# A change to a kernel

A Trainium2 kernel in raw Bass. Each change is traced through the code before it is run; then its result is given, and at the end why.

## The inputs

From the reference program:

~~~python
kernel_name = 'mk_seq_preln_d1_jaxref_r4_9157f5'
~~~

The reference program's inputs, by name, type and shape:

~~~text
L0_attn_hidden_states: float32 [2, 1024, 512]
L0_attn_residual: float32 [2, 512, 512]
L0_attn_W_in: float32 [512, 2368]
L0_attn_conv_w: float32 [1280, 4]
L0_attn_conv_b: float32 [1280]
L0_attn_A_log: float32 [64]
L0_attn_D: float32 [64]
L0_attn_dt_bias: float32 [64]
L0_attn_norm_w: float32 [1024]
L0_attn_W_out: float32 [1024, 512]
L0_attn_mup_vector: float32 [2368]
L0_ffn_gate_w: float32 [1408, 512]
L0_ffn_up_w: float32 [1408, 512]
L0_ffn_down_w: float32 [512, 1408]
L0_ffn_gate_s: float32 [1408]
L0_ffn_up_s: float32 [1408]
L0_ffn_down_s: float32 [512]
~~~

## The kernel

This version passes the check below. Parts that the changes do not touch are left out, as marked.

~~~python
import concourse.bass as bass
from concourse import mybir
from contextlib import ExitStack
import numpy as np
F32 = mybir.dt.float32
F32R = mybir.dt.float32r
ACT = mybir.ActivationFunctionType
ALU = mybir.AluOpType
P = 128
BATCH, LEN, HID = 2, 1024, 512
D_SSM, STATE, HEADS, TAPS = 1024, 128, 64, 4
HEAD = D_SSM // HEADS
INTER = 1408
EPS = 1e-5
BLOCKS = LEN // P
TOK = BATCH * P
KT = HID // P
ZT = D_SSM // P
CT = ZT + 2
PT = ZT + CT + 1
COLS = PT * P
GROUPS = 8
GH = HEADS // GROUPS
POOL_TILES = 3
RING = 4
EVENTS = 10
PIECES = EVENTS + ZT // 2
DT_AT = 2 * D_SSM + 2 * STATE
AHEAD = 1
LOGN = 12
C_MUP, C_CW, C_CB, C_D, C_NW, C_DTB, C_ALOG = 0, PT, PT + 4 * CT, PT + 5 * CT, PT + 5 * CT + ZT, PT + 5 * CT + 2 * ZT, PT + 5 * CT + 2 * ZT + 1
C_N = C_ALOG + 1
MT = INTER // P
BT = 512
NB = BATCH * LEN // BT
TT = BT // P
RAW_SLOTS = 3
def log1p_coefficients():
    k = np.arange(LOGN)
    nodes = 0.5 + 0.5 * np.cos(np.pi * (2 * k + 1) / (2 * LOGN))
    cheb = np.polynomial.chebyshev.Chebyshev.fit(nodes, np.log1p(nodes) / nodes, LOGN - 1, domain=[0, 1])
    return [float(c) for c in cheb.convert(kind=np.polynomial.Polynomial, domain=[-1, 1], window=[-1, 1]).coef]
def mixer_phase(nc, x, w_in, w_out, packed, decay_dram, x1_dram):
    with ExitStack() as ctx:
        def sb(name, shape, dt=F32):
            return ctx.enter_context(nc.sbuf_tensor(name, shape, dt))
        def sem(name):
            return ctx.enter_context(nc.semaphore(name))
# ... lines 49 to 56 left out
        xn_hi, xn_lo = sb("xn_hi", [P, KT, TOK], F32R), sb("xn_lo", [P, KT, TOK], F32R)
# ... lines 58 to 79 left out
        def pb(name, banks=1):
            return ctx.enter_context(nc.psum_tensor(name, [P, 512 * banks], F32))
# ... lines 82 to 91 left out
        hi_made, lo_made = sem("hi_made"), sem("lo_made")
# ... lines 93 to 129 left out
        def by_k(t, k):
            return t.rearrange("p (k n) -> p k n", k=k)
# ... lines 132 to 135 left out
        LANDED_X, EARLY, LANDED_XRES = 6, EVENTS + 1, EVENTS + 2
        def piece(n):
            if n < EVENTS:
                tiles = event_tiles(n)
                cols = slice(tiles[0] * P, (tiles[-1] + 1) * P)
                return win_hi[:, :, cols], win_lo[:, :, cols], by_k(landing[n], KT)
            k = slice(2 * (n - EVENTS), 2 * (n - EVENTS) + 2)
            return wout_hi[:, k, :], wout_lo[:, k, :], by_k(landing[n], 2)
        CONV_RUNS = [[ZT, ZT + 1], list(range(POOL_TILES)), list(range(POOL_TILES, ZT))]
        CONV_ORDER = [m for run in CONV_RUNS for m in run]
        TAP_AT = {mk: n for n, mk in enumerate((m, k) for run in (0, 2) for k in range(1, TAPS) for m in CONV_RUNS[run])}
        N_TAPS = len(TAP_AT)
        eye1 = eye[:, 0, :]
        flat = "p g t -> p (g t)"
        SLOT_USES = GROUPS // RING
        POOL_MIXES = (GROUPS - 3, GROUPS - 1)
        POOL_BLOCK = sum(POOL_MIXES)
        DVE_BLOCK = BATCH * GROUPS - POOL_BLOCK
        def col(at):
            return consts[:, at:at + 1]
# ... lines 156 to 172 left out
            def store_decay(j):
                sp.wait_ge(decay_cut, j + 1)
                sp.dma_start(decay_dram[bass.ds(j, 1), :, :, :].rearrange("a b h t -> (a b h) t"), decay[:]).then_inc(decay_out, 16)
# ... lines 176 to 187 left out
            def body(i, first, last):
                if not last:
                    sp.wait_ge(xn_turned, 2 * i + 2)
                    sp.dma_start(xin[:], x_by_block[bass.ds(i + 1, 1)].rearrange("a p b h -> (a p) b h")).then_inc(x_in, 16)
                for g in range(RING, GROUPS):
                    load_decays(i, 0, g)
                load_res(i, 0, first)
                for g in range(RING):
                    load_decays(i, 1, g)
                for g in range(RING, GROUPS):
                    load_decays(i, 1, g)
                load_res(i, 1, first)
                if not last:
                    store_decay(i + 1)
                    sp.wait_ge(decay_out, 16 * i + 32)
                    for g in range(RING):
                        load_decays(i + 1, 0, g)
# ... lines 205 to 225 left out
            def norm_scale(j):
                pool.wait_ge(moments_made, 2 * j + 2)
                pool.tensor_tensor(spread[:], moments[:, :, 1], eps[:], ALU.add).then_inc(eps_added, 1)
                pool.wait_ge(eps_added, j + 1)
                pool.tensor_tensor(rstd[:], spread[:], minus_half[:], ALU.pow).then_inc(rstd_made, 1)
# ... lines 231 to 248 left out
            def mix(i, b, g):
                c = 2 * i + b
                slot = ring[:, g % RING, :, :]
                pool.wait_ge(end_kept, GROUPS * c + g + 1)
                pool.wait_ge(tok_kept, c + 1)
                pool.tensor_tensor(slot, slot, tok_cb[b].unsqueeze(1).to_broadcast([P, GH, P]),
                                   ALU.mult).then_inc(mixed_pool, 1)
# ... lines 256 to 261 left out
            def fold_squares(c):
                pool.wait_ge(squared, c + 1)
                half = ZT // 2
                pool.tensor_tensor(gated[:, 0:half, :], gated[:, 0:half, :], gated[:, half:, :], ALU.add).then_inc(sq_folded, 1)
# ... lines 266 to 270 left out
            def body(i, first, last):
                for b in range(BATCH):
                    prev = 2 * i + b - 1
                    opening = first and b == 0
                    for g in range(RING):
                        mix(i, b, g)
                        if g == 1 and b == 0 and not last:
                            norm_scale(i + 1)
                    if not last:
                        fade_state(i, b)
                    if not opening:
                        fold_squares(prev)
                    for g in range(RING, GROUPS):
                        if g < POOL_MIXES[b]:
                            mix(i, b, g)
                        if b == 1 and g < RING + TAPS - 1 and not last:
                            add_taps(i + 1, g - RING + 1)
                        if g == (RING if b == 0 else RING + 2) and not opening:
                            rms_scale(prev, 1 - b)
# ... lines 290 to 296 left out
        def _(act):
            act.wait_ge(consts_in, 16)
            act.activation(neg_a[:], col(C_ALOG), ACT.Exp).then_inc(a_made, 1)
            def weight_hi(n):
                act.wait_ge(raw_in[n], 32 if n == 0 else 16)
                hi, lo, raw = piece(n)
                if n < EVENTS:
                    act.activation(hi, raw, ACT.Copy).then_inc(hi_made, 1)
                    return
                for k in range(2):
                    made = act.activation(hi[:, k, :], raw[:, k, :], ACT.Copy, scale=col(C_NW + 2 * (n - EVENTS) + k))
                made.then_inc(hi_made, 1)
            def norm_hi(j, b):
                act.wait_ge(xn_turned, 2 * j + b + 1)
                act.activation(xn_hi[:, :, b * P:(b + 1) * P], ps_proj[b][:].rearrange("p (k t) -> p k t", k=KT),
                               ACT.Copy).then_inc(xn_hi_made, 1)
            def evacuate(j, e):
                act.wait_ge(projected, EVENTS * j + e + 1)
                if e == 0:
                    act.wait_ge(dt_made, j)
                    for made, part, f in ((dt_abs, dt_e, ACT.Abs), (evacuated, dt_v, ACT.Relu)):
                        for b in range(BATCH):
                            r = slice(b * HEADS, (b + 1) * HEADS)
                            last = act.activation(part[r, :], ps_proj[0][r, b * P:(b + 1) * P], f,
                                                  bias=consts[r, C_DTB:C_DTB + 1], scale=consts[r, C_MUP + PT - 1:C_MUP + PT])
                        last.then_inc(made, 1)
                    act.wait_ge(dt_abs, j + 1)
                    act.activation(dt_e[:], dt_e[:], ACT.Exp, scale=-1.0).then_inc(dt_exp, 1)
                    return
                if e == 1:
                    act.wait_ge(halo_kept, j)
                if e == 6:
                    act.wait_ge(gate_made, 2 * j)
                for half, m in enumerate(event_tiles(e)):
                    src = ps_proj[e % 2][:, half * TOK:(half + 1) * TOK].rearrange("p (b t) -> p b t", b=BATCH)
                    if m < ZT:
                        made = act.activation(sz[:, m, :, :], src, ACT.Silu, scale=col(C_MUP + m))
                    else:
                        made = act.activation(cin[:, m - ZT, :, TAPS - 1:], src, ACT.Copy, scale=col(C_MUP + m))
                made.then_inc(evacuated, 1)
            def make_decay(j):
                act.wait_ge(dt_made, j + 1)
                act.wait_ge(decay_out, 16 * j)
                act.activation(decay[:], dt_run[:, 0, :], ACT.Exp, scale=neg_a[:]).then_inc(decay_made, 1)
# ... lines 341 to 373 left out
            def keep_whole(i):
                act.wait_ge(whole_made, i + 1)
                act.wait_ge(state_faded, 2 * i)
                act.activation(whole[:].rearrange("p b h -> p (b h)"), ps_whole, ACT.Copy).then_inc(whole_kept, 1)
            def make_skip(i, b):
                act.wait_ge(conv_made, CT * (i + 1))
                act.wait_ge(y_made, 2 * i + b)
                for m in range(ZT):
                    made = act.activation(skip[:, m, :], cx[:, m, b, :], ACT.Copy, scale=col(C_D + m))
                made.then_inc(skip_made, 1)
# ... lines 384 to 387 left out
            def square(c):
                act.wait_ge(g_split, c + 1)
                act.activation(gated[:], gated[:], ACT.Square).then_inc(squared, 1)
            def mean_square(c, b):
                act.wait_ge(ss_made, c + 1)
                act.wait_ge(rs_made, c)
                act.activation(gvar[:, b:b + 1], ps_ss, ACT.Copy, scale=1.0 / D_SSM).then_inc(gvar_made, 1)
            def store_x1(i, b, c):
                act.wait_ge(x1_made, c + 1)
                act.dma_start(x1_by_block[bass.ds(i, 1), :, b, :].rearrange("a p h -> (a p) h"),
                              xres[:, b, :]).then_inc(x1_out[b], 16)
            def body(i, first, last):
                c = 2 * i
                keep_tok(i, 0)
                if not first:
                    gate_hi(c - 1)
                evacuate(i, 6)
                if not first:
                    make_skip(i, 0)
                evacuate(i, 7)
                if not first:
                    square(c - 1)
                    store_x1(i - 1, 0, c - 2)
                keep_whole(i)
                evacuate(i, 8)
                evacuate(i, 9)
                if not last:
                    norm_hi(i + 1, 0)
                    norm_hi(i + 1, 1)
                if not first:
                    mean_square(c - 1, 1)
                else:
                    for n in range(EARLY, PIECES):
                        weight_hi(n)
                    act.wait_ge(lo_made, PIECES)
                    make_skip(i, 0)
                if not last:
                    evacuate(i + 1, 0)
                keep_tok(i, 1)
                gate_hi(c)
                if not last:
                    evacuate(i + 1, 1)
                make_skip(i, 1)
                square(c)
                if not first:
                    store_x1(i - 1, 1, c - 1)
                if not last:
                    evacuate(i + 1, 2)
                    first_taps(i + 1, 0)
                    make_decay(i + 1)
                    evacuate(i + 1, 3)
                    first_taps(i + 1, 1)
                    scale_taps(i + 1, 1)
                    evacuate(i + 1, 4)
                    scale_taps(i + 1, 2)
                    evacuate(i + 1, 5)
                    first_taps(i + 1, 2)
                    scale_taps(i + 1, 3)
                mean_square(c, 0)
                if not last:
                    for run in range(3):
                        conv_silu(i + 1, run)
                    keep_halo(i + 1)
# ... lines 451 to 479 left out
            keep_halo(0)
            act.wait_ge(lo_made, EVENTS)
            body(0, True, False)
            with act.Fori(1, BLOCKS - 1) as i:
# ... lines 484 to 494 left out
        def _(dve):
            def weight_lo(n):
                dve.wait_ge(hi_made, n + 1)
                hi, lo, raw = piece(n)
                if n < EVENTS:
                    dve.tensor_tensor(lo, raw, hi, ALU.subtract).then_inc(lo_made, 1)
                    return
                for k in range(2):
                    made = dve.scalar_tensor_tensor(lo[:, k, :], raw[:, k, :], col(C_NW + 2 * (n - EVENTS) + k),
                                                    hi[:, k, :], ALU.mult, ALU.subtract)
                made.then_inc(lo_made, 1)
            def norm_stats(j):
                dve.wait_ge(x_in, 16 * j + 16)
# ... lines 508 to 513 left out
            def normalise(j):
                dve.wait_ge(rstd_made, j + 1)
                for b in range(BATCH):
                    dve.tensor_scalar(xin[:, b, :], xin[:, b, :], moments[:, b, 0:1], rstd[:, b:b + 1],
                                      ALU.subtract, ALU.mult).then_inc(xn_made, 1)
            def norm_lo(j, b):
                dve.wait_ge(xn_hi_made, 2 * j + b + 1)
                t = slice(b * P, (b + 1) * P)
                dve.tensor_tensor(xn_lo[:, :, t], ps_proj[b][:].rearrange("p (k t) -> p k t", k=KT), xn_hi[:, :, t],
                                  ALU.subtract).then_inc(xn_split, 1)
            def softplus(j, opening=False):
                dve.wait_ge(dt_exp, j + 1)
                dve.tensor_scalar(dt_p[:], dt_e[:], log_c[-1], None, ALU.mult).then_inc(soft_step, 1)
                for n, c in enumerate(reversed(log_c[:-1])):
                    dve.wait_ge(soft_step, LOGN * j + n + 1)
                    dve.scalar_tensor_tensor(dt_p[:], dt_p[:], c, dt_e[:], ALU.add, ALU.mult).then_inc(soft_step, 1)
                dve.wait_ge(soft_step, LOGN * (j + 1))
                if not opening:
                    dve.wait_ge(tok_turned, 2 * j - 1)
                dve.tensor_tensor(dt_run[:, 0, :], dt_v[:], dt_p[:], ALU.add).then_inc(dt_made, 1)
# ... lines 534 to 549 left out
            PAIR = HEADS // 2
            def xpad_half(odd):
                at = odd * 3 * HEAD
                return by_pair[:, :, at:at + HEAD]
            def pick(by_head, odd):
                v = by_head.rearrange("p (q o) -> p q o", o=2)[:, :, odd:odd + 1]
                return v.to_broadcast([P, PAIR, HEAD])
            def by_head_half(t, odd):
                return t.rearrange("p (q o d) -> p q o d", o=2, d=HEAD)[:, :, odd, :]
            def make_xpad(i, b):
                c = 2 * i + b
                dve.wait_ge(x_turned, c + 1)
                dve.wait_ge(tok_kept, c + 1)
                dve.wait_ge(ring_free, GROUPS * c)
                for odd in range(2):
                    dve.tensor_tensor(xpad_half(odd), by_head_half(ps_x[:], odd), pick(tok_dt[b], odd),
# ... lines 566 to 572 left out
            def scan(i, b, g):
                dve.wait_ge(ring_in[g % RING], 16 * (SLOT_USES * (2 * i + b) + g // RING + 1))
                slot = ring[:, g % RING, :, :].rearrange(flat)
                dve.tensor_tensor_scan(slot, slot, eye[:].rearrange(flat), 0.0, ALU.mult, ALU.add).then_inc(scanned, 1)
            def keep_end(i, b, g):
                dve.wait_ge(scanned, GROUPS * (2 * i + b) + g + 1)
                dve.tensor_copy(to_end[:, g * GH:(g + 1) * GH], ring[:, g % RING, :, P - 1]).then_inc(end_kept, 1)
            def mix(i, b, g):
                c = 2 * i + b
                slot = ring[:, g % RING, :, :]
                dve.wait_ge(end_kept, GROUPS * c + g + 1)
                dve.tensor_tensor(slot, slot, tok_cb[b].unsqueeze(1).to_broadcast([P, GH, P]),
                                  ALU.mult).then_inc(mixed, 1)
            def make_xw(i, b):
                c = 2 * i + b
                dve.wait_ge(end_kept, GROUPS * (c + 1))
                dve.wait_ge(carry_added, c + 1)
                for odd in range(2):
                    dve.tensor_tensor(by_head_half(rows[:], odd), xpad_half(odd), pick(to_end[:], odd),
                                      ALU.mult).then_inc(xw_made, 1)
# ... lines 593 to 596 left out
            def make_y(c):
                dve.wait_ge(ring_free, GROUPS * (c + 1))
                dve.wait_ge(skip_made, c + 1)
                dve.wait_ge(ss_made, c)
                dve.tensor_tensor(gated[:].rearrange("p m t -> p (m t)"), skip[:].rearrange("p m t -> p (m t)"), ps_y[:],
                                  ALU.add).then_inc(y_made, 1)
            def gate(i, b, c):
                dve.wait_ge(y_made, c + 1)
                dve.wait_ge(evacuated, EVENTS * i + EVENTS)
                dve.tensor_tensor(gated[:], gated[:], sz[:, :, b, :], ALU.mult).then_inc(gate_made, 1)
            def gate_lo(c):
                dve.wait_ge(g_hi_made, c + 1)
                dve.tensor_tensor(g_lo[:], gated[:], g_hi[:], ALU.subtract).then_inc(g_split, 1)
            def make_x1(i, b, c):
                dve.wait_ge(out_made, c + 1)
                dve.wait_ge(rs_made, c + 1)
                dve.wait_ge(xres_in[b], 16 * i + 16)
                dve.scalar_tensor_tensor(xres[:, b, :], ps_out[:], rs[:, b:b + 1], xres[:, b, :],
                                         ALU.mult, ALU.add).then_inc(x1_made, 1)
            def scan_keep(i, b, g):
                scan(i, b, g)
                keep_end(i, b, g)
            def turn_over(i, b, first, last):
                opening = first and b == 0
                prev = 2 * i + b - 1
                scan_keep(i, b, 0)
                if not opening:
                    make_y(prev)
                    if not (last and b == 1):
                        update_state(prev, 1 - b)
                    gate(i if b else i - 1, 1 - b, prev)
                make_xpad(i, b)
                scan_keep(i, b, 1)
                scale_carry(i, b)
                if b == 0 and not last:
                    norm_stats(i + 1)
                if not first:
                    make_x1(i - 1, b, prev - 1)
                if not opening:
                    gate_lo(prev)
                scan_keep(i, b, 2)
                scan_keep(i, b, 3)
            def body(i, first, last):
                turn_over(i, 0, first, last)
                if not last:
                    normalise(i + 1)
                for g in range(RING, GROUPS):
                    scan_keep(i, 0, g)
                if not last:
                    norm_lo(i + 1, 0)
                    norm_lo(i + 1, 1)
                for g in range(POOL_MIXES[0], GROUPS):
                    mix(i, 0, g)
                make_xw(i, 0)
                if first:
                    for n in range(EARLY, PIECES):
                        weight_lo(n)
                turn_over(i, 1, first, last)
                if not last:
                    softplus(i + 1)
                scan_keep(i, 1, 4)
                if not last:
                    conv_taps(i + 1, 0)
                    run_decay(i + 1)
                for g in range(5, GROUPS):
                    scan_keep(i, 1, g)
                if not last:
                    conv_taps(i + 1, 2)
                for g in range(POOL_MIXES[1], GROUPS):
                    mix(i, 1, g)
                if not last:
                    make_xw(i, 1)
# ... lines 669 to 697 left out
        def _(pe):
# ... lines 699 to 721 left out
            def turn_tok(i, b, opening=False):
# ... lines 723 to 731 left out
                else:
                    pe.wait_ge(whole_kept, i + 1)
                pe.matmul(ps_tok[:, P:2 * P], cx[:, ZT, b, :], cx[:, ZT + 1, b, :], start=True, stop=True).then_inc(tok_turned, 1)
            def turn_x(i, b, updated):
                pe.wait_ge(conv_made, CT * (i + 1))
# ... lines 737 to 749 left out
            def whole_decay(i):
                pe.wait_ge(tok_kept, 2 * i + 1)
                pe.matmul(ps_whole, last_row[:], tok[:, 3 * P:4 * P], start=True, stop=True).then_inc(whole_made, 1)
            def add_carry(i, b):
                c = 2 * i + b
# ... lines 755 to 760 left out
            def group(i, b, g):
# ... lines 762 to 764 left out
                else:
                    pe.wait_ge(mixed, DVE_BLOCK * i + b * (GROUPS - POOL_MIXES[0]) + g - POOL_MIXES[b] + 1)
                for q in range(2):
                    for pair in range(GH // 2):
# ... lines 769 to 778 left out
            def project_out(c):
                pe.wait_ge(g_split, c + 1)
                pe.wait_ge(x1_made, c)
                if isinstance(c, int) and c == 0:
                    pe.wait_ge(lo_made, PIECES)
                for k in range(ZT):
                    pe.matmul(ps_out[:], g_hi[:, k, :], wout_hi[:, k, :], start=(k == 0), stop=False)
# ... lines 786 to 795 left out
            def body(i, first, last):
                c = 2 * i
                turn_tok(i, 0, first)
                if not first:
                    update(c - 1, 1)
                project(i, 6, [0])
                turn_x(i, 0, True)
                project(i, 6, [1])
                carry(i, 0)
                whole_decay(i)
                project(i, 7, [0])
                add_carry(i, 0)
                group(i, 0, 0)
                project(i, 7, [1])
                group(i, 0, 1)
                project(i, 8)
                group(i, 0, 2)
                project(i, 9)
                group(i, 0, 3)
                if not last:
                    turn_xn(i + 1, 0)
                    turn_xn(i + 1, 1)
                if not first:
                    project_out(c - 1)
                    sum_squares(c - 1, i, c + 1)
                group(i, 0, 4)
                group(i, 0, 5)
                if not last:
                    project(i + 1, 0)
                group(i, 0, 6)
                group(i, 0, 7)
                turn_tok(i, 1)
                if not last:
                    update(c, 0)
                    project(i + 1, 1, [0])
                turn_x(i, 1, not last)
                if not last:
                    project(i + 1, 1, [1])
                carry(i, 1)
                if not last:
                    project(i + 1, 2, [0])
                add_carry(i, 1)
                group(i, 1, 0)
                if not last:
                    project(i + 1, 2, [1])
                group(i, 1, 1)
                if not last:
                    project(i + 1, 3)
                group(i, 1, 2)
                if not last:
                    project(i + 1, 4)
                group(i, 1, 3)
                if not last:
                    project(i + 1, 5)
                sum_squares(c, i, c + 2)
                group(i, 1, 4)
                project_out(c)
                for g in range(5, GROUPS):
                    group(i, 1, g)
# ... lines 855 to 857 left out
            for e in range(6):
                pe.wait_ge(lo_made, e + 1)
                project(0, e)
            pe.wait_ge(filled, 2)
            pe.wait_ge(lo_made, EVENTS)
            body(0, True, False)
            with pe.Fori(1, BLOCKS - 1) as i:
# ... lines 865 to 869 left out
def mlp_phase(nc, x1_dram, gate_w, up_w, down_w, packed, down_s, out):
    with ExitStack() as ctx:
        def sb(name, shape, dt=F32):
            return ctx.enter_context(nc.sbuf_tensor(name, shape, dt))
        def sem(name):
            return ctx.enter_context(nc.semaphore(name))
        up = {"gate": (sb("wg_hi", [P, KT, INTER], F32R), sb("wg_lo", [P, KT, INTER], F32R)),
              "up": (sb("wu_hi", [P, KT, INTER], F32R), sb("wu_lo", [P, KT, INTER], F32R))}
        wd_hi, wd_lo = sb("wd_hi", [P, MT, HID], F32R), sb("wd_lo", [P, MT, HID], F32R)
        h_hi, h_lo = sb("h_hi", [P, MT, BT], F32R), sb("h_lo", [P, MT, BT], F32R)
        xn_hi, xn_lo = sb("x1n_hi", [P, KT, BT], F32R), sb("x1n_lo", [P, KT, BT], F32R)
        xin = sb("x1_in_sb", [P, TT, HID])
        res = sb("res", [P, 2, HID])
        silu_g, hidden = sb("silu_g", [P, 2, BT]), sb("hidden", [P, 2, BT])
        raw = sb("raw", [P, RAW_SLOTS, BT])
        scale_d = sb("scale_d", [P, HID])
        scales = sb("scales", [P, 2 * MT])
        eye = sb("eye2", [P, P])
        minus_half, eps = sb("minus_half2", [P, TT]), sb("eps2", [P, TT])
        stats, moments = sb("stats2", [P, TT, 6]), sb("moments2", [P, TT, 2])
        spread, rstd = sb("spread2", [P, TT]), sb("rstd2", [P, TT])
        pb = [ctx.enter_context(nc.psum_tensor(f"pb{n}", [P, BT], F32)) for n in range(8)]
        ps_g, ps_u, ps_t, ps_o = pb[0:2], pb[2:4], pb[4:6], pb[6:8]
        raw_in = [sem(f"wraw_in{n}") for n in range(RAW_SLOTS)]
        hi_made, lo_made = sem("whi_made"), sem("wlo_made")
        scales_in, x_in, res_in, stored = sem("scales_in"), sem("x1_in"), [sem("res_in0"), sem("res_in1")], [sem("stored0"), sem("stored1")]
        zeroed, filled = sem("zeroed2"), sem("filled2")
        stats_made, stats_seen, moments_made, eps_added, rstd_made = sem("stats2_made"), sem("stats2_seen"), sem("moments2_made"), sem("eps2_added"), sem("rstd2_made")
        xn_made, turned, xhi_made, split = sem("x1n_made"), sem("x1n_turned"), sem("x1n_hi_made"), sem("x1n_split")
        gu_made, silu_made, hidden_made, hhi_made, h_split = sem("gu_made"), sem("silu_made"), sem("hidden_made"), sem("hhi_made"), sem("h_split")
        down_made, down_scaled, out_ready = sem("down_made"), sem("down_scaled"), sem("out_ready")
        tokens = x1_dram.rearrange("b l h -> (b l) h")
# ... lines 902 to 904 left out
        down_t = down_w.rearrange("(m p) n -> p m n", p=P)
        pieces = [("gate", 0), ("up", 0), ("gate", 1), ("up", 1)]
        ahead = len(pieces)
        with_tile = []
        for m in range(MT):
            more = [("gate", m + 2), ("up", m + 2)] if m + 2 < MT else []
            with_tile.append(range(len(pieces), len(pieces) + len(more) + 1))
            pieces += more + [("down", m)]
        def piece(n, part):
            kind, m = pieces[n]
            r = raw[:, n % RAW_SLOTS, :]
            if kind == "down":
                return (wd_hi, wd_lo)[part][:, m, :], r
            return up[kind][part][:, :, m * P:(m + 1) * P], r.rearrange("p (k n) -> p k n", k=KT)
        def t_cols(t):
            return slice(t * P, (t + 1) * P)
        block = ctx.enter_context(nc.Block())
        @block.sync
        def _(sp):
            def load_x(j):
                sp.dma_start(xin[:], x_by_block[bass.ds(j, 1)].rearrange("a p t h -> (a p) t h")).then_inc(x_in, 16)
            for free in stored:
                sp.sem_inc(free, AHEAD)
            load_x(0)
            sp.dma_start(scales[:], packed).then_inc(scales_in, 16)
            sp.dma_start(scale_d[:], down_s.to_broadcast([P, HID])).then_inc(scales_in, 16)
            for n, (kind, m) in enumerate(pieces):
                if n == 2 * ahead:
                    sp.wait_ge(turned, TT)
                    load_x(1)
                if n >= RAW_SLOTS:
                    sp.wait_ge(lo_made, n - RAW_SLOTS + 1)
                src = down_t[:, m, :] if kind == "down" else (gate_t if kind == "gate" else up_t)[:, :, m * P:(m + 1) * P]
                sp.dma_start(piece(n, 0)[1], src).then_inc(raw_in[n % RAW_SLOTS], 16)
            def body(j, first, last):
                for t in range(TT):
                    if t == 1 and not (first or last):
                        sp.wait_ge(turned, TT * j + TT)
                        load_x(j + 1)
                    sp.wait_ge(stored[t % 2], AHEAD + 16 * (2 * j + t // 2))
                    sp.dma_start(res[:, t % 2, :], x_by_block[bass.ds(j, 1), :, t, :].rearrange("a p h -> (a p) h")).then_inc(res_in[t % 2], 16)
                    if t >= 1:
                        store(j, t - 1)
                store(j, TT - 1)
            def store(j, t):
                sp.wait_ge(out_ready, AHEAD + TT * j + t + 1)
                sp.dma_start(out_by_block[bass.ds(j, 1), :, t, :].rearrange("a p h -> (a p) h"), res[:, t % 2, :]).then_inc(stored[t % 2], 16)
            body(0, True, False)
            with sp.Fori(1, NB - 1) as j:
                body(j, False, False)
            body(NB - 1, False, True)
            for n in range(2):
                sp.wait_ge(stored[n], AHEAD + 16 * 2 * NB)
        @block.gpsimd
        def _(pool):
            pool.sem_inc(out_ready, AHEAD)
            pool.memset(minus_half[:], -0.5).then_inc(zeroed, 1)
            pool.memset(eps[:], EPS).then_inc(zeroed, 1)
            pool.memset(eye[:], 0.0).then_inc(zeroed, 1)
            pool.wait_ge(zeroed, 3)
            pool.affine_select(out=eye[:], in_=eye[:], compare_op=ALU.not_equal, fill=1.0, base=0,
                               pattern=[[-1, P]], channel_multiplier=1).then_inc(filled, 1)
            def norm_scale(j):
                pool.wait_ge(moments_made, TT * j + TT)
                pool.tensor_tensor(spread[:], moments[:, :, 1], eps[:], ALU.add).then_inc(eps_added, 1)
                pool.wait_ge(eps_added, j + 1)
                pool.tensor_tensor(rstd[:], spread[:], minus_half[:], ALU.pow).then_inc(rstd_made, 1)
            def body(j, last):
                if not last:
                    norm_scale(j + 1)
                for t in range(TT):
                    pool.wait_ge(down_scaled, AHEAD + TT * j + t + 1)
                    pool.wait_ge(res_in[t % 2], 16 * (2 * j + t // 2 + 1))
                    pool.tensor_tensor(res[:, t % 2, :], res[:, t % 2, :], hidden[:, t % 2, :], ALU.add).then_inc(out_ready, 1)
            norm_scale(0)
            with pool.Fori(0, NB - 1) as j:
                body(j, False)
            body(NB - 1, True)
        @block.scalar
        def _(act):
            def weight_hi(n):
                act.wait_ge(raw_in[n % RAW_SLOTS], 16 * (n // RAW_SLOTS + 1))
                hi, r = piece(n, 0)
                act.activation(hi, r, ACT.Copy).then_inc(hi_made, 1)
            def norm_hi(j, t):
                act.wait_ge(turned, TT * j + t + 1)
                act.activation(xn_hi[:, :, t_cols(t)], ps_t[t % 2][:].rearrange("p (k t) -> p k t", k=KT), ACT.Copy).then_inc(xhi_made, 1)
            def body(j, first, last):
                for m in range(MT):
                    n = MT * j + m
                    if first:
                        for w in with_tile[m]:
                            weight_hi(w)
                    act.wait_ge(gu_made, n + 1)
                    if m >= 2:
                        act.wait_ge(hidden_made, AHEAD + n - 1)
                    else:
                        act.wait_ge(hidden_made, AHEAD + MT * j)
                    act.activation(silu_g[:, m % 2, :], ps_g[m % 2][:], ACT.Silu, scale=scales[:, m:m + 1]).then_inc(silu_made, 1)
                    act.wait_ge(hidden_made, AHEAD + n + 1)
                    act.activation(h_hi[:, m, :], hidden[:, m % 2, :], ACT.Copy).then_inc(hhi_made, 1)
                if not last:
                    for t in range(TT):
                        norm_hi(j + 1, t)
            for n in range(ahead):
                weight_hi(n)
            act.wait_ge(scales_in, 32)
            for t in range(TT):
                norm_hi(0, t)
            body(0, True, False)
            with act.Fori(1, NB - 1) as j:
                body(j, False, False)
            body(NB - 1, False, True)
        @block.vector
        def _(dve):
            def norm(j):
                dve.wait_ge(x_in, 16 * j + 16)
                for t in range(TT):
                    dve.bn_stats(stats[:, t, :], xin[:, t, :]).then_inc(stats_made, 1)
                dve.wait_ge(stats_made, TT * j + TT)
                dve.sem_inc(stats_seen, 1)
                for t in range(TT):
                    dve.bn_aggr(moments[:, t, :], stats[:, t, :]).then_inc(moments_made, 1)
            def normalise(j):
                dve.wait_ge(rstd_made, j + 1)
                for t in range(TT):
                    dve.tensor_scalar(xin[:, t, :], xin[:, t, :], moments[:, t, 0:1], rstd[:, t:t + 1],
                                      ALU.subtract, ALU.mult).then_inc(xn_made, 1)
            def norm_lo(j, t):
                dve.wait_ge(xhi_made, TT * j + t + 1)
                dve.tensor_tensor(xn_lo[:, :, t_cols(t)], ps_t[t % 2][:].rearrange("p (k t) -> p k t", k=KT),
                                  xn_hi[:, :, t_cols(t)], ALU.subtract).then_inc(split, 1)
            def scale_down(j, t):
                dve.wait_ge(down_made, TT * j + t + 1)
                if t >= 2:
                    dve.wait_ge(out_ready, AHEAD + TT * j + t - 1)
                dve.tensor_tensor(hidden[:, t % 2, :], ps_o[t % 2][:], scale_d[:], ALU.mult).then_inc(down_scaled, 1)
            def weight_lo(n):
                dve.wait_ge(hi_made, n + 1)
                lo, r = piece(n, 1)
                dve.tensor_tensor(lo, r, piece(n, 0)[0], ALU.subtract).then_inc(lo_made, 1)
            def body(j, first, last):
                for m in range(MT):
                    n = MT * j + m
                    if first:
                        for w in with_tile[m]:
                            weight_lo(w)
                    dve.wait_ge(silu_made, n + 1)
                    if m >= 2:
                        dve.wait_ge(h_split, n - 1)
                    else:
                        dve.wait_ge(out_ready, AHEAD + TT * j)
                    dve.scalar_tensor_tensor(hidden[:, m % 2, :], ps_u[m % 2][:], scales[:, MT + m:MT + m + 1],
                                             silu_g[:, m % 2, :], ALU.mult, ALU.mult).then_inc(hidden_made, 1)
                    dve.wait_ge(hhi_made, n + 1)
                    dve.tensor_tensor(h_lo[:, m, :], hidden[:, m % 2, :], h_hi[:, m, :], ALU.subtract).then_inc(h_split, 1)
                    if m == 2 and not last:
                        norm(j + 1)
                    if m == 5 and not last:
                        normalise(j + 1)
                dve.wait_ge(h_split, MT * j + MT)
                scale_down(j, 0)
                scale_down(j, 1)
                if not last:
                    for t in range(TT):
                        norm_lo(j + 1, t)
                scale_down(j, 2)
                scale_down(j, 3)
            for free in (hidden_made, down_scaled):
                dve.sem_inc(free, AHEAD)
            norm(0)
            normalise(0)
            for n in range(ahead):
                weight_lo(n)
            for t in range(TT):
                norm_lo(0, t)
            body(0, True, False)
            with dve.Fori(1, NB - 1) as j:
                body(j, False, False)
            body(NB - 1, False, True)
        @block.tensor
        def _(pe):
            def turn(j, t):
                pe.wait_ge(xn_made, TT * j + t + 1)
                if t >= 2:
                    pe.wait_ge(split, TT * j + t - 1)
                for k in range(KT):
                    made = pe.transpose(ps_t[t % 2][:, k * P:(k + 1) * P], xin[:, t, k * P:(k + 1) * P], eye[:])
                made.then_inc(turned, 1)
            def product(out_ps, w, cols):
                hi, lo = w
                for k in range(KT):
                    pe.matmul(out_ps, hi[:, k, cols], xn_hi[:, k, :], start=(k == 0), stop=False)
                    pe.matmul(out_ps, hi[:, k, cols], xn_lo[:, k, :], start=False, stop=False)
                    made = pe.matmul(out_ps, lo[:, k, cols], xn_hi[:, k, :], start=False, stop=(k == KT - 1))
                return made
            def down(j, t):
                if t >= 2:
                    pe.wait_ge(down_scaled, AHEAD + TT * j + t - 1)
                else:
                    pe.wait_ge(down_scaled, AHEAD + TT * j)
                for m in range(MT):
                    pe.matmul(ps_o[t % 2][:], h_hi[:, m, t_cols(t)], wd_hi[:, m, :], start=(m == 0), stop=False)
                    pe.matmul(ps_o[t % 2][:], h_hi[:, m, t_cols(t)], wd_lo[:, m, :], start=False, stop=False)
                    made = pe.matmul(ps_o[t % 2][:], h_lo[:, m, t_cols(t)], wd_hi[:, m, :], start=False, stop=(m == MT - 1))
                made.then_inc(down_made, 1)
            def body(j, first, last):
                pe.wait_ge(split, TT * j + TT)
                for m in range(MT):
                    n = MT * j + m
                    if first:
                        pe.wait_ge(lo_made, pieces.index(("up", m)) + 1)
                    if m >= 2:
                        pe.wait_ge(hidden_made, AHEAD + n - 1)
                    else:
                        pe.wait_ge(hidden_made, AHEAD + MT * j)
                    product(ps_g[m % 2][:], up["gate"], slice(m * P, (m + 1) * P))
                    product(ps_u[m % 2][:], up["up"], slice(m * P, (m + 1) * P)).then_inc(gu_made, 1)
                if first:
                    pe.wait_ge(lo_made, len(pieces))
                pe.wait_ge(h_split, MT * j + MT)
                down(j, 0)
                down(j, 1)
                if not last:
                    for t in range(TT):
                        turn(j + 1, t)
                down(j, 2)
                down(j, 3)
            pe.wait_ge(filled, 1)
            for t in range(TT):
                turn(0, t)
            body(0, True, False)
            with pe.Fori(1, NB - 1) as j:
                body(j, False, False)
            body(NB - 1, False, True)
def kernel(**inputs):
    import concourse.bacc as bacc
    from concourse.bass_utils import run_bass_kernel_spmd
    a = {name: np.ascontiguousarray(v) for name, v in inputs.items()}
    A, M = "L0_attn_", "L0_ffn_"
    def by_tile(v, width=P):
        return v.reshape(-1, width).T
    mup = a[A + "mup_vector"]
    dt_at = 2 * D_SSM + 2 * STATE
    twice = lambda v: np.concatenate([v, v]).reshape(P, 1)
    mixer_consts = np.concatenate([
        by_tile(mup[:dt_at]), twice(mup[dt_at:]),
        a[A + "conv_w"].reshape(CT, P, TAPS).transpose(1, 0, 2).reshape(P, CT * TAPS),
        by_tile(a[A + "conv_b"]), by_tile(np.repeat(a[A + "D"], HEAD)), by_tile(a[A + "norm_w"]),
        twice(a[A + "dt_bias"]), twice(a[A + "A_log"])], axis=1)
    mlp_scales = np.concatenate([by_tile(a[M + "gate_s"]), by_tile(a[M + "up_s"])], axis=1)
    arrays = {
        "x": a[A + "hidden_states"], "w_in": a[A + "W_in"], "w_out": a[A + "W_out"], "mixer_consts": mixer_consts,
        "gate_w": a[M + "gate_w"].T, "up_w": a[M + "up_w"].T, "down_w": a[M + "down_w"].T,
        "mlp_scales": mlp_scales, "down_s": a[M + "down_s"].reshape(1, HID),
    }
    arrays = {name: np.ascontiguousarray(v) for name, v in arrays.items()}
    nc = bacc.Bacc("TRN2", target_bir_lowering=False, num_devices=1, dynamic_dma_scratch_size=2048)
    d = {name: nc.dram_tensor(name, v.shape, mybir.dt.from_np(v.dtype), kind="ExternalInput").ap() for name, v in arrays.items()}
    out = nc.dram_tensor("out", (BATCH, LEN, HID), F32, kind="ExternalOutput").ap()
    decay_dram = nc.dram_tensor("decay_dram", (BLOCKS, BATCH, HEADS, P), F32, kind="Internal").ap()
    x1_dram = nc.dram_tensor("x1_dram", (BATCH, LEN, HID), F32, kind="Internal").ap()
    mixer_phase(nc, d["x"], d["w_in"], d["w_out"], d["mixer_consts"], decay_dram, x1_dram)
    mlp_phase(nc, x1_dram, d["gate_w"], d["up_w"], d["down_w"], d["mlp_scales"], d["down_s"], out)
    r = run_bass_kernel_spmd(nc, [arrays], core_ids=[0])
    return r.results[0]["out"]
~~~

## The check

Each version is built for the chip and then run in the instruction-level simulator with its race detector on. The run must end, and the outputs must be finite and agree with the reference within bounds. A version can fail by a data race, a semaphore race, a deadlock, NaN or inf, wrong values, a read of memory that it has not written, or a refusal by the build. The simulator fills memory that was never written with NaN and refuses most reads of bytes that still belong to an earlier tile.

## Change 1, to the kernel above

~~~diff
--- before.py
+++ after.py
@@ -4,6 +4,7 @@
 import numpy as np
 F32 = mybir.dt.float32
 F32R = mybir.dt.float32r
+I32 = mybir.dt.int32
 ACT = mybir.ActivationFunctionType
 ALU = mybir.AluOpType
 P = 128
@@ -35,6 +36,7 @@
 NB = BATCH * LEN // BT
 TT = BT // P
 RAW_SLOTS = 3
+PIECES2 = 3 * MT
 def log1p_coefficients():
     k = np.arange(LOGN)
     nodes = 0.5 + 0.5 * np.cos(np.pi * (2 * k + 1) / (2 * LOGN))
@@ -409,6 +411,9 @@
                     square(c - 1)
                     store_x1(i - 1, 0, c - 2)
                 keep_whole(i)
+                if first:
+                    for n in range(EARLY, PIECES):
+                        weight_hi(n)
                 evacuate(i, 8)
                 evacuate(i, 9)
                 if not last:
@@ -417,8 +422,6 @@
                 if not first:
                     mean_square(c - 1, 1)
                 else:
-                    for n in range(EARLY, PIECES):
-                        weight_hi(n)
                     act.wait_ge(lo_made, PIECES)
                     make_skip(i, 0)
                 if not last:
@@ -640,17 +643,19 @@
                 turn_over(i, 0, first, last)
                 if not last:
                     normalise(i + 1)
-                for g in range(RING, GROUPS):
-                    scan_keep(i, 0, g)
+                scan_keep(i, 0, 4)
+                scan_keep(i, 0, 5)
+                if first:
+                    for n in range(EARLY, PIECES):
+                        weight_lo(n)
+                scan_keep(i, 0, 6)
+                scan_keep(i, 0, 7)
                 if not last:
                     norm_lo(i + 1, 0)
                     norm_lo(i + 1, 1)
                 for g in range(POOL_MIXES[0], GROUPS):
                     mix(i, 0, g)
                 make_xw(i, 0)
-                if first:
-                    for n in range(EARLY, PIECES):
-                        weight_lo(n)
                 turn_over(i, 1, first, last)
                 if not last:
                     softplus(i + 1)
@@ -885,6 +890,8 @@
         scale_d = sb("scale_d", [P, HID])
         scales = sb("scales", [P, 2 * MT])
         eye = sb("eye2", [P, P])
+        lo_max = sb("lo_max", [P, PIECES2 + 1])
+        lo_row, lo_any = sb("lo_row", [1, P]), sb("lo_any", [1, 1])
         minus_half, eps = sb("minus_half2", [P, TT]), sb("eps2", [P, TT])
         stats, moments = sb("stats2", [P, TT, 6]), sb("moments2", [P, TT, 2])
         spread, rstd = sb("spread2", [P, TT]), sb("rstd2", [P, TT])
@@ -892,6 +899,7 @@
         ps_g, ps_u, ps_t, ps_o = pb[0:2], pb[2:4], pb[4:6], pb[6:8]
         raw_in = [sem(f"wraw_in{n}") for n in range(RAW_SLOTS)]
         hi_made, lo_made = sem("whi_made"), sem("wlo_made")
+        max_made, row_in, any_made = sem("max_made"), sem("row_in"), sem("any_made")
         scales_in, x_in, res_in, stored = sem("scales_in"), sem("x1_in"), [sem("res_in0"), sem("res_in1")], [sem("stored0"), sem("stored1")]
         zeroed, filled = sem("zeroed2"), sem("filled2")
         stats_made, stats_seen, moments_made, eps_added, rstd_made = sem("stats2_made"), sem("stats2_seen"), sem("moments2_made"), sem("eps2_added"), sem("rstd2_made")
@@ -908,8 +916,9 @@
         with_tile = []
         for m in range(MT):
             more = [("gate", m + 2), ("up", m + 2)] if m + 2 < MT else []
-            with_tile.append(range(len(pieces), len(pieces) + len(more) + 1))
-            pieces += more + [("down", m)]
+            more += [("down", k) for k in ([m] if m < MT - 2 else [m, m + 1] if m == MT - 2 else [])]
+            with_tile.append(range(len(pieces), len(pieces) + len(more)))
+            pieces += more
         def piece(n, part):
             kind, m = pieces[n]
             r = raw[:, n % RAW_SLOTS, :]
@@ -949,6 +958,8 @@
             def store(j, t):
                 sp.wait_ge(out_ready, AHEAD + TT * j + t + 1)
                 sp.dma_start(out_by_block[bass.ds(j, 1), :, t, :].rearrange("a p h -> (a p) h"), res[:, t % 2, :]).then_inc(stored[t % 2], 16)
+            sp.wait_ge(max_made, PIECES2 + 1)
+            sp.dma_start(lo_row[:], lo_max[:, PIECES2:]).then_inc(row_in, 16)
             body(0, True, False)
             with sp.Fori(1, NB - 1) as j:
                 body(j, False, False)
@@ -969,17 +980,24 @@
                 pool.tensor_tensor(spread[:], moments[:, :, 1], eps[:], ALU.add).then_inc(eps_added, 1)
                 pool.wait_ge(eps_added, j + 1)
                 pool.tensor_tensor(rstd[:], spread[:], minus_half[:], ALU.pow).then_inc(rstd_made, 1)
-            def body(j, last):
-                if not last:
+            def body(j, first, last):
+                if not (first or last):
                     norm_scale(j + 1)
                 for t in range(TT):
                     pool.wait_ge(down_scaled, AHEAD + TT * j + t + 1)
                     pool.wait_ge(res_in[t % 2], 16 * (2 * j + t // 2 + 1))
                     pool.tensor_tensor(res[:, t % 2, :], res[:, t % 2, :], hidden[:, t % 2, :], ALU.add).then_inc(out_ready, 1)
             norm_scale(0)
-            with pool.Fori(0, NB - 1) as j:
-                body(j, False)
-            body(NB - 1, True)
+            for n in range(PIECES2):
+                if n == with_tile[3][0]:
+                    norm_scale(1)
+                pool.wait_ge(hi_made, n + 1)
+                lo, r = piece(n, 1)
+                pool.tensor_tensor(lo, r, piece(n, 0)[0], ALU.subtract).then_inc(lo_made, 1)
+            body(0, True, False)
+            with pool.Fori(1, NB - 1) as j:
+                body(j, False, False)
+            body(NB - 1, False, True)
         @block.scalar
         def _(act):
             def weight_hi(n):
@@ -1039,16 +1057,21 @@
                 if t >= 2:
                     dve.wait_ge(out_ready, AHEAD + TT * j + t - 1)
                 dve.tensor_tensor(hidden[:, t % 2, :], ps_o[t % 2][:], scale_d[:], ALU.mult).then_inc(down_scaled, 1)
-            def weight_lo(n):
-                dve.wait_ge(hi_made, n + 1)
-                lo, r = piece(n, 1)
-                dve.tensor_tensor(lo, r, piece(n, 0)[0], ALU.subtract).then_inc(lo_made, 1)
+            def lo_part_max(n):
+                dve.wait_ge(lo_made, n + 1)
+                lo = piece(n, 1)[0].bitcast(I32)
+                dve.tensor_reduce(lo_max[:, n:n + 1], lo, mybir.AxisListType.X if pieces[n][0] == "down" else mybir.AxisListType.XY,
+                                  ALU.max, apply_absolute_value=True).then_inc(max_made, 1)
             def body(j, first, last):
                 for m in range(MT):
                     n = MT * j + m
                     if first:
                         for w in with_tile[m]:
-                            weight_lo(w)
+                            lo_part_max(w)
+                        if m == MT - 2:
+                            dve.wait_ge(max_made, PIECES2)
+                            dve.tensor_reduce(lo_max[:, PIECES2:], lo_max[:, 0:PIECES2], mybir.AxisListType.X,
+                                              ALU.max, apply_absolute_value=True).then_inc(max_made, 1)
                     dve.wait_ge(silu_made, n + 1)
                     if m >= 2:
                         dve.wait_ge(h_split, n - 1)
@@ -1058,6 +1081,9 @@
                                              silu_g[:, m % 2, :], ALU.mult, ALU.mult).then_inc(hidden_made, 1)
                     dve.wait_ge(hhi_made, n + 1)
                     dve.tensor_tensor(h_lo[:, m, :], hidden[:, m % 2, :], h_hi[:, m, :], ALU.subtract).then_inc(h_split, 1)
+                    if first and m == MT - 1:
+                        dve.wait_ge(row_in, 16)
+                        dve.tensor_reduce(lo_any[:], lo_row[:], mybir.AxisListType.X, ALU.max, apply_absolute_value=True).then_inc(any_made, 1)
                     if m == 2 and not last:
                         norm(j + 1)
                     if m == 5 and not last:
@@ -1075,7 +1101,7 @@
             norm(0)
             normalise(0)
             for n in range(ahead):
-                weight_lo(n)
+                lo_part_max(n)
             for t in range(TT):
                 norm_lo(0, t)
             body(0, True, False)
@@ -1091,24 +1117,28 @@
                 for k in range(KT):
                     made = pe.transpose(ps_t[t % 2][:, k * P:(k + 1) * P], xin[:, t, k * P:(k + 1) * P], eye[:])
                 made.then_inc(turned, 1)
-            def product(out_ps, w, cols):
+            def product(out_ps, w, cols, with_lo):
                 hi, lo = w
                 for k in range(KT):
                     pe.matmul(out_ps, hi[:, k, cols], xn_hi[:, k, :], start=(k == 0), stop=False)
-                    pe.matmul(out_ps, hi[:, k, cols], xn_lo[:, k, :], start=False, stop=False)
-                    made = pe.matmul(out_ps, lo[:, k, cols], xn_hi[:, k, :], start=False, stop=(k == KT - 1))
+                    made = pe.matmul(out_ps, hi[:, k, cols], xn_lo[:, k, :], start=False, stop=(not with_lo and k == KT - 1))
+                    if with_lo:
+                        made = pe.matmul(out_ps, lo[:, k, cols], xn_hi[:, k, :], start=False, stop=(k == KT - 1))
                 return made
-            def down(j, t):
+            def down(j, t, with_lo):
                 if t >= 2:
                     pe.wait_ge(down_scaled, AHEAD + TT * j + t - 1)
                 else:
                     pe.wait_ge(down_scaled, AHEAD + TT * j)
                 for m in range(MT):
+                    if t == 0 and m >= MT - 2:
+                        pe.wait_ge(h_split, MT * j + m + 1)
                     pe.matmul(ps_o[t % 2][:], h_hi[:, m, t_cols(t)], wd_hi[:, m, :], start=(m == 0), stop=False)
-                    pe.matmul(ps_o[t % 2][:], h_hi[:, m, t_cols(t)], wd_lo[:, m, :], start=False, stop=False)
+                    if with_lo:
+                        pe.matmul(ps_o[t % 2][:], h_hi[:, m, t_cols(t)], wd_lo[:, m, :], start=False, stop=False)
                     made = pe.matmul(ps_o[t % 2][:], h_lo[:, m, t_cols(t)], wd_hi[:, m, :], start=False, stop=(m == MT - 1))
                 made.then_inc(down_made, 1)
-            def body(j, first, last):
+            def gate_up(j, first, with_lo):
                 pe.wait_ge(split, TT * j + TT)
                 for m in range(MT):
                     n = MT * j + m
@@ -1118,25 +1148,34 @@
                         pe.wait_ge(hidden_made, AHEAD + n - 1)
                     else:
                         pe.wait_ge(hidden_made, AHEAD + MT * j)
-                    product(ps_g[m % 2][:], up["gate"], slice(m * P, (m + 1) * P))
-                    product(ps_u[m % 2][:], up["up"], slice(m * P, (m + 1) * P)).then_inc(gu_made, 1)
-                if first:
-                    pe.wait_ge(lo_made, len(pieces))
-                pe.wait_ge(h_split, MT * j + MT)
-                down(j, 0)
-                down(j, 1)
+                    product(ps_g[m % 2][:], up["gate"], slice(m * P, (m + 1) * P), with_lo)
+                    product(ps_u[m % 2][:], up["up"], slice(m * P, (m + 1) * P), with_lo).then_inc(gu_made, 1)
+            def finish(j, last, with_lo):
+                pe.wait_ge(h_split, MT * j + MT - 2)
+                down(j, 0, with_lo)
+                down(j, 1, with_lo)
                 if not last:
                     for t in range(TT):
                         turn(j + 1, t)
-                down(j, 2)
-                down(j, 3)
+                down(j, 2, with_lo)
+                down(j, 3, with_lo)
+            def rest(with_lo):
+                finish(0, False, with_lo)
+                with pe.Fori(1, NB - 1) as j:
+                    gate_up(j, False, with_lo)
+                    finish(j, False, with_lo)
+                gate_up(NB - 1, False, with_lo)
+                finish(NB - 1, True, with_lo)
             pe.wait_ge(filled, 1)
             for t in range(TT):
                 turn(0, t)
-            body(0, True, False)
-            with pe.Fori(1, NB - 1) as j:
-                body(j, False, False)
-            body(NB - 1, False, True)
+            gate_up(0, True, True)
+            pe.wait_ge(lo_made, PIECES2)
+            pe.wait_ge(any_made, 1)
+            with pe.If(pe.value_load(lo_any[:].bitcast(I32)) != 0):
+                rest(True)
+            with pe.Else():
+                rest(False)
 def kernel(**inputs):
     import concourse.bacc as bacc
     from concourse.bass_utils import run_bass_kernel_spmd
~~~

### Trace

1. Hunks in order.
- Names `I32` and `PIECES2 = 3 * MT` = 33.
- Mixer ACT: `weight_hi(11..13)` moves from after `norm_hi` to after `keep_whole(0)`. It touches `raw_in`, `hi_made`, `wout_hi`.
- Mixer DVE: `weight_lo(11..13)` moves from after `make_xw(0, 0)` to between scans 5 and 6 of batch 0. It touches `lo_made`, `wout_lo`.
- MLP: tensors `lo_max` [128,34], `lo_row` [1,128], `lo_any` [1,1]; semaphores `max_made`, `row_in`, `any_made`.
- `with_tile`: the last two down pieces both go to m = 9.
- SP: transfer of `lo_max[:, 33:]` to `lo_row` before `body(0)`.
- Pool: makes the lo parts; `norm_scale(1)` sits at n = `with_tile[3][0]`; bodies are split.
- DVE: `lo_part_max`, a total at m = 9, `lo_any` at m = 10.
- PE: `with_lo` flag, finer `h_split` waits, and a branch on `lo_any`.

2. Mixer move, cycle? DVE `weight_lo(13)` waits `hi_made` 14. ACT reaches it after `evacuate(0, 6)`, `evacuate(0, 7)` and `keep_whole(0)`. `evacuate(0, 7)` waits `projected` 8, which PE gives at `project(0, 7, [1])`, after `group(0, 0, 0)`. That group needs Pool's mix 0 (`end_kept` 1) and the carry, all from `turn_over(0, 0)` on DVE, ahead of the moved block. `keep_whole` waits `whole_made` 1, made by PE earlier still. DVE scan 5 needs slot 1 back, hence `group(0, 0, 1)`, which PE issues before `project(0, 8)`. No printed wait leads from the ACT block to DVE's scans 6 or 7. Going the other way, PE's `project(0, 8)` and ACT's `evacuate(0, 8)` only come later. The order is acyclic.

3. Mixer move, data. The hi part still waits `raw_in[n]`; the lo part still waits `hi_made`; the count order 12, 13, 14 is unchanged. `make_skip(0, 0)` still waits `lo_made` 14, and `project_out(0)` waits it too. SP's printed body only loads decays and residuals, so an earlier `lo_made` can only release it sooner. The places of `landing` and `wout_hi`, and the waits in `load_res`, are left out and are not guessed.

4. SBUF total, since the phase is close to full. Weights: 6 × 22528 = 135168. `h_hi`, `h_lo`: 45056, sum 180224. `x1n`: 16384, 196608. `xin` 8192, 204800. `res` 4096, 208896. `silu_g` and `hidden` 8192, 217088. `raw` 6144, 223232. `scale_d` 2048, 225280. `scales` 88, `eye2` 512, the two [P,4] constants 32, `stats` 96, `moments` 32, `spread` and `rstd` 32: 226072. New: 136 + 512 + 4 = 652, giving 226724. The Trainium skill's SBUF page gives 224 KiB = 229376 per partition; less the 2048 of scratch that the code names, 227328. That leaves 604 bytes. Rounding each small tensor to 32 adds 124. It fits, with small builder constants unlisted.

5. Piece list. Start 4. m = 0: gate2, up2, down0 (4..6). m = 1: 7..9. m = 2: 10..12. m = 3 starts at 13. m = 8: 28..30. m = 9: down9, down10 (31, 32). m = 10: an empty range. Total 4 + 27 + 2 = 33 = `PIECES2`. `with_tile[3][0]` is evaluated on a nonempty range, 13.

6. Raw ring with three slots. ACT waits `raw_in[n % 3]` ≥ 16·(n//3 + 1); Pool waits `hi_made` n + 1, so the landed data is ordered for it through ACT; SP waits `lo_made` n − 2 before reusing a slot. For n = 3: SP waits `lo_made` 1, given after Pool read slot 0, and ACT's read preceded that. For n = 32: `lo_made` 30, Pool's n = 29, whose hi is made by ACT at m = 8. ACT at m = 9 wants pieces 31 and 32, whose loads need only `lo_made` 29 and 30. The ring advances to the end. Pool touches only SBUF there, so its subtract does not break the rule that Pool cannot access PSUM.

7. Does Pool's `norm_scale(1)` at n = 13 block the chain? It waits `moments_made` 8, from DVE's `norm(1)` at the end of m = 2. DVE at m = 2 needs `lo_made` up to 13, Pool's n = 12, already done. It also needs `silu_made` 3, where PE waits `lo_made` 6 for up2. `norm(1)` waits `x_in` 32; SP sends `load_x(1)` at n = 8, after `turned` 4. PE gives `turned` 4 with `split` 1 and 2, from DVE's `norm_lo(0, 0)` and `norm_lo(0, 1)`, behind `lo_part_max(0..3)`; those need raw loads up to n = 3 only. Everything needed precedes n = 13. DVE then meets `lo_part_max(13)` only at m = 3. `normalise(1)` at m = 5 finds `rstd_made` 2.

8. Later norm scales. NB = 4. Body 0 skips the scale, j = 1 makes scale 2, j = 2 makes scale 3, body 3 none. `eps_added` and `rstd_made` run 1, 2, 3, 4 with no repetition.

9. Maxima. `lo_part_max(n)` waits `lo_made` n + 1 and writes column n. At m = 9 all 33 columns are issued, `max_made` 33 is waited, which covers the read after write on the same engine, and the total goes to column 33 with count 34. All of columns 0..32 are written. Input views are int32 of the same width; the output is fp32. A nonzero bit pattern has nonzero absolute value in fp32, so only an all-zero lo part gives 0. A count of −0.0 as nonzero would merely choose the full branch. The vector page computes integers in fp32, exact below 2^24; rounding above that never yields 0.

10. Row transfer. SP waits `max_made` 34, then copies 128 single words into one partition's row; element counts agree, 128 and 128, though the shapes are [1,128] and [128,1]. Whether the builder wants equal shapes is not stated. Both last dims are unit-step. Partition comes from dim 0 on both sides. DVE waits `row_in` 16, the whole increment of the only DMA on it. SP is held before `body(0)`, so residual loads wait: Pool's adds need `res_in`, yet `max_made` 34 needs neither residuals nor `down`. DVE's m < 2 wait `out_ready` ≥ 1 is met by Pool's opening `sem_inc`. No cycle.

11. Branch. `gate_up(0, True, True)` runs the full product. PE waits `lo_made` 33 and `any_made` 1, then loads the word. DVE gives `any_made` in m = 10 after `h_split` 11, needing no further PE work. fp32 zero has bits 0, so the comparison is right. PE alone branches; both arms issue the same increments: `down_made` 4 per block, `gu_made` 11, `turned` 4. Other engines cannot tell them apart. Loop j = 1..2 and then block 3 match the old sequence.

12. Without lo: `product` ends with the `hi`·`xn_lo` matmul, `stop` at k = 3, and `made` is defined. In `down` the last matmul is still h_lo·wd_hi at m = 10. The dropped terms are products with zeros.

13. Finer waits in `down`. j = 0: entry waits `h_split` 9, covering m = 0..8; at t = 0, m = 9 waits 10 and m = 10 waits 11. j = 3: 42, 43, 44. t = 1..3 follow in program order on PE. `h_split` n + 1 also implies `hhi_made` n + 1. The `ps_o[0]` group stays open during the wait, alone in its bank, which the PSUM page permits because `first_mm` of another group would have to hit the same bank. Can ACT overwrite `h_hi` for j + 1 too early? It needs `gu_made` of j + 1, issued after `down(j, 3)`; the TensorE page has matmuls complete in program order.

14. `xn` reuse: `norm_hi(j + 1, t)` waits `turned` of j + 1, issued after `gate_up(j)`, so its readers have finished. `ps_t` banks: t < 2 follows the `split` 4j + 4 wait in `gate_up`.

15. Weighing. No printed line gives a cycle, an unordered pair or a wrong value. The riskiest new access is PE's load of `lo_any`, closed by `pe.wait_ge(any_made, 1)` behind `row_in` 16. Residual risk lies in the build, with the [1,128] from [128,1] transfer and the absolute maximum on int32, and in the unseen mixer landing places. The forecast is a pass.

Verdict before the run: it passes the check (chance of passing: 80 in 100).

### Result

The version passed the check.

## Why change 1 passed

A near version deadlocked:

~~~text
DeadlockException: Deadlock detected!
simulate(): machine quiescent with 59 timeline(s) still parked — deadlock:
  core 0 I-3830: parked on SemWait { wait: SyncWait { sync_type: semaphore, id: 190, ant_name: Some("wlo_made"), wait_mode: sem_ge_imm, wait_value: Some(26), wait_reg: None }, receive_overhead_ns: 0 }
  core 0 I-4009: parked on SemWait { wait: SyncWait { sync_type: semaphore, id: 189, ant_name: Some("whi_made"), wait_mode: sem_ge_imm, wait_value: Some(26), wait_reg: None }, receive_overhead_ns: 35 }
[cut]
~~~

From that version to this one:

~~~diff
--- before.py
+++ after.py
@@ -981,6 +981,6 @@
                 pool.wait_ge(eps_added, j + 1)
                 pool.tensor_tensor(rstd[:], spread[:], minus_half[:], ALU.pow).then_inc(rstd_made, 1)
-            def body(j, last):
-                if not last:
+            def body(j, first, last):
+                if not (first or last):
                     norm_scale(j + 1)
                 for t in range(TT):
@@ -990,10 +990,13 @@
             norm_scale(0)
             for n in range(PIECES2):
+                if n == with_tile[3][0]:
+                    norm_scale(1)
                 pool.wait_ge(hi_made, n + 1)
                 lo, r = piece(n, 1)
                 pool.tensor_tensor(lo, r, piece(n, 0)[0], ALU.subtract).then_inc(lo_made, 1)
-            with pool.Fori(0, NB - 1) as j:
-                body(j, False)
-            body(NB - 1, True)
+            body(0, True, False)
+            with pool.Fori(1, NB - 1) as j:
+                body(j, False, False)
+            body(NB - 1, False, True)
         @block.scalar
         def _(act):
~~~

The riskiest point is Pool, which now makes all 33 lo parts in one loop before its first body. The rule comes from the code: DVE's `normalise(1)` at m = 5 waits `rstd_made` 2, and only Pool's `norm_scale(1)` gives it. This version calls it at `if n == with_tile[3][0]:`, that is n = 13. Its own wait, `moments_made` 8, comes from DVE at the end of m = 2, which needs lo parts only up to n = 12.

In the near version the call stood in `body(j, False)`, after all 33 pieces. DVE then stopped at m = 5 and never made the hidden tile of m = 6. ACT at m = 6 had issued `weight_hi` for pieces 22 to 24, then stayed at `act.wait_ge(hidden_made, AHEAD + n + 1)`. So `whi_made` stood at 25. Pool, at n = 25, waited for 26, as the message prints. SP, at n = 28, waited `n - RAW_SLOTS + 1` = 26 on `wlo_made`, the other printed wait. The cycle is Pool, ACT, DVE, Pool. The message names two waits; the DVE and ACT members follow from the code.

The split bodies then skip the scale for j = 0, so `rstd_made` counts 1, 2, 3, 4.

On a chip. No chip run of this version is shown, and a pass in the simulator leaves that open.

The trace in hindsight. Step 7 decided it, with step 8 for the counts. Step 3 is false: "SP's printed body only loads decays and residuals"; it also loads `xin` and calls `store_decay(i + 1)`, none waiting on `lo_made`. Step 11 is false: "`turned` 4 per block"; `finish(NB - 1, True, with_lo)` makes none, so each arm gives 12 over blocks 0 to 2, and its `gu_made` is 33, since block 0's 11 precede the branch. Both arms still match. Steps 2 and 3 rested partly on left-out lines; step 4 guessed the scratch charge. The pass settles, for builder and simulator, the space, the [128,1] to [1,128] transfer, the int32 absolute maximum and the hidden mixer places. If the inputs' lo parts are always zero or always not, one arm of the branch was not run.

To carry over. When a per-block engine is given a long start-up loop, check each signal it used to give in its first block: if another engine needs that signal before the loop's later inputs can exist, it must be issued before the loop waits for those later inputs, after its own inputs are ready.
